# Layernorm, gated linear-scan attention and ternary-weight FFN with a residual sum

A Trainium2 kernel in raw Bass for eight cores, and a series of changes to it. Each change is traced through the code, then its result is given.

Each core handles one sequence of 4096 tokens. A first loop of 64 steps (8 token blocks by 8 feature slices) multiplies the normalised, transposed tokens by three bf16 weight matrices, applies sigmoid and tanh on the scalar engine, scans along tokens on the vector engine and stores the result in `scr_hT`. A second loop of 32 token tiles by 8 slots runs gate and up matmuls against ternary fp8 weights, quantises `H`, transposes it into the two `qT` buffers, and interleaves `down` calls through the table `place`. Each `down` scales its PSUM bank by `bc`, a broadcast row of per-token scales, adds the scan result and the residual, and stores to `out`. Order comes from hand-built semaphores: each `Line` records one queue, `do` and `dma` return tokens, and `need` turns tokens into waits.

## The reference

~~~python
import numpy as np
import jax
import jax.numpy as jnp
def _softmax(x, axis=-1):
    return jax.nn.softmax(x, axis=axis)
def _gelu(x):
    return jax.nn.gelu(x, approximate=True)
def _silu(x):
    return jax.nn.silu(x)
def _sigmoid(x):
    return jax.nn.sigmoid(x)
def _layernorm(x, axis=-1, eps=1e-5):
    m = jnp.mean(x, axis=axis, keepdims=True)
    v = jnp.var(x, axis=axis, keepdims=True)
    return (x - m) / jnp.sqrt(v + eps)
def _scatter_add(tgt, idx, src, axis=0):
    return tgt.at[idx].add(src)
def _segment_sum(src, seg, n):
    return jax.ops.segment_sum(src, seg, n)
kernel_name = 'mk_prb_d1_jaxref_1024_896dfb'
def setup_inputs(seed: int = 0):
    np.random.seed(seed)
    _w = jnp.asarray
    def _L0_attn_setup():
        import jax, jax.numpy as jnp
        import numpy as np
        D_MODEL = 1024
        B, S = (4, 4096)
        def _linear_scan(x_scan, a):
            def combine(l, r):
                al, xl = l
                ar, xr = r
                return (al * ar, ar * xl + xr)
            _, h = jax.lax.associative_scan(combine, (a, x_scan), axis=1)
            return h
        key = jax.random.key(seed)
        ks = jax.random.split(key, 4)
        scale = 1.0 / np.sqrt(D_MODEL)
        return {'x': jax.random.normal(ks[0], (B, S, D_MODEL), dtype=jnp.float32), 'Wg': jax.random.normal(ks[1], (D_MODEL, D_MODEL), dtype=jnp.float32) * scale, 'bg': jnp.zeros((D_MODEL,), dtype=jnp.float32), 'Wv': jax.random.normal(ks[2], (D_MODEL, D_MODEL), dtype=jnp.float32) * scale, 'bv': jnp.zeros((D_MODEL,), dtype=jnp.float32), 'Wd': jax.random.normal(ks[3], (D_MODEL, D_MODEL), dtype=jnp.float32) * scale, 'bd': jnp.ones((D_MODEL,), dtype=jnp.float32)}
    _L0_attn_in = _L0_attn_setup()
    def _L0_ffn_setup():
        import jax, jax.numpy as jnp
        import numpy as np
        HIDDEN = 1024
        INNER = 4096
        def _weight_quant(w):
            scale = 1.0 / jnp.clip(jnp.mean(jnp.abs(w)), 1e-05)
            wq = jnp.clip(jnp.round(w * scale), -1.0, 1.0) / scale
            return w + jax.lax.stop_gradient(wq - w)
        def _act_quant(x):
            scale = 127.0 / jnp.clip(jnp.max(jnp.abs(x), axis=-1, keepdims=True), 1e-05)
            xq = jnp.clip(jnp.round(x * scale), -128.0, 127.0) / scale
            return x + jax.lax.stop_gradient(xq - x)
        def _bitlinear(x, w):
            return jnp.einsum('bsi,oi->bso', _act_quant(x), _weight_quant(w))
        key = jax.random.key(seed)
        k0, k1, k2, k3 = jax.random.split(key, 4)
        x = jax.random.normal(k0, (4, 2048, HIDDEN), dtype=jnp.float32)
        w_gate = jax.random.normal(k1, (INNER, HIDDEN), dtype=jnp.float32) / np.sqrt(HIDDEN)
        w_up = jax.random.normal(k2, (INNER, HIDDEN), dtype=jnp.float32) / np.sqrt(HIDDEN)
        w_down = jax.random.normal(k3, (HIDDEN, INNER), dtype=jnp.float32) / np.sqrt(INNER)
        return {'x': x, 'w_gate': w_gate, 'w_up': w_up, 'w_down': w_down}
    _L0_ffn_in = _L0_ffn_setup()
    _d = {
        "L0_attn_x": _L0_attn_in["x"],
        "L0_attn_Wg": _L0_attn_in["Wg"],
        "L0_attn_bg": _L0_attn_in["bg"],
        "L0_attn_Wv": _L0_attn_in["Wv"],
        "L0_attn_bv": _L0_attn_in["bv"],
        "L0_attn_Wd": _L0_attn_in["Wd"],
        "L0_attn_bd": _L0_attn_in["bd"],
        "L0_ffn_w_gate": _L0_ffn_in["w_gate"],
        "L0_ffn_w_up": _L0_ffn_in["w_up"],
        "L0_ffn_w_down": _L0_ffn_in["w_down"],
    }
    _x0 = _d["L0_attn_x"]
    _d["L0_attn_x"] = jax.random.normal(jax.random.fold_in(jax.random.key(seed), 1), (8, 4096, 1024), dtype=_x0.dtype)
    del _x0
    return _d
def reference(L0_attn_x, L0_attn_Wg, L0_attn_bg, L0_attn_Wv, L0_attn_bv, L0_attn_Wd, L0_attn_bd, L0_ffn_w_gate, L0_ffn_w_up, L0_ffn_w_down):
    def _L0_attn_ref(x, Wg, bg, Wv, bv, Wd, bd):
        import jax, jax.numpy as jnp
        import numpy as np
        D_MODEL = 1024
        B, S = (4, 4096)
        def _linear_scan(x_scan, a):
            def combine(l, r):
                al, xl = l
                ar, xr = r
                return (al * ar, ar * xl + xr)
            _, h = jax.lax.associative_scan(combine, (a, x_scan), axis=1)
            return h
        g = jnp.einsum('bsd,de->bse', x, Wg) + bg
        v = jnp.einsum('bsd,de->bse', x, Wv) + bv
        d = jnp.einsum('bsd,de->bse', x, Wd) + bd
        x_scan = jax.nn.sigmoid(g) * jnp.tanh(v)
        a = 0.001 + 0.998 * jax.nn.sigmoid(d)
        return _linear_scan(x_scan, a)
    def _L0_ffn_ref(x, w_gate, w_up, w_down):
        import jax, jax.numpy as jnp
        import numpy as np
        HIDDEN = 1024
        INNER = 4096
        def _weight_quant(w):
            scale = 1.0 / jnp.clip(jnp.mean(jnp.abs(w)), 1e-05)
            wq = jnp.clip(jnp.round(w * scale), -1.0, 1.0) / scale
            return w + jax.lax.stop_gradient(wq - w)
        def _act_quant(x):
            scale = 127.0 / jnp.clip(jnp.max(jnp.abs(x), axis=-1, keepdims=True), 1e-05)
            xq = jnp.clip(jnp.round(x * scale), -128.0, 127.0) / scale
            return x + jax.lax.stop_gradient(xq - x)
        def _bitlinear(x, w):
            return jnp.einsum('bsi,oi->bso', _act_quant(x), _weight_quant(w))
        gate = jax.nn.silu(_bitlinear(x, w_gate))
        up = _bitlinear(x, w_up)
        return _bitlinear(gate * up, w_down)
    x = L0_attn_x
    xn = _layernorm(x, axis=-1)
    x = x + _L0_attn_ref(xn, L0_attn_Wg, L0_attn_bg, L0_attn_Wv, L0_attn_bv, L0_attn_Wd, L0_attn_bd) + _L0_ffn_ref(xn, L0_ffn_w_gate, L0_ffn_w_up, L0_ffn_w_down)
    return x
~~~

## The kernel

This version passes the check below.

~~~python
import numpy as np
import concourse.bass as bass
import concourse.mybir as mybir
from concourse.bass_utils import run_bass_kernel_spmd
from contextlib import ExitStack
F32 = mybir.dt.float32
BF16 = mybir.dt.bfloat16
FP8 = mybir.dt.float8e4
I32 = mybir.dt.int32
AF = mybir.ActivationFunctionType
OP = mybir.AluOpType
AX = mybir.AxisListType
MAGIC = 12582912.0
RSQRT_SEED = 1597463007.0
T_TOK = 4096
D = 1024
INNER = 4096
TB = 512
NB = T_TOK // TB
NT = T_TOK // 128
EPS = 1e-5
SB0 = 16512
A0 = SB0
B0 = A0 + 32768
C0 = B0 + 32768
D0 = C0 + 32768
E0 = D0 + 65536
class Sem:
    def __init__(self, name):
        self.name = name
        self.h = None
        self.n = 0
class Line:
    def __init__(self, sem):
        self.sem = sem
        self.code = []
        self.passed = {}
    def need(self, toks):
        for tok in toks:
            if tok is None:
                continue
            sem, val = tok
            if self.passed.get(sem.name, 0) < val:
                self.passed[sem.name] = val
                self.code.append(lambda e, _s=sem, _v=val: e.wait_ge(_s.h, _v))
    def do(self, build, *toks):
        self.need(toks)
        sem = self.sem
        sem.n += 1
        self.code.append(lambda e, _b=build, _s=sem: _b(e).then_inc(_s.h, 1))
        return (sem, sem.n)
    def plain(self, build, *toks):
        self.need(toks)
        self.code.append(lambda e, _b=build: _b(e))
    def dma(self, sem, build, *toks):
        self.need(toks)
        sem.n += 16
        self.code.append(lambda e, _b=build, _s=sem: _b(e).then_inc(_s.h, 16))
        return (sem, sem.n)
    def run(self, e):
        for f in self.code:
            f(e)
def build_program():
    nc = bass.Bass("TRN2", target_bir_lowering=False)
    d_x = nc.dram_tensor("x", [T_TOK, D], F32, kind="ExternalInput").ap()
    d_xT = nc.dram_tensor("xT", [NB, 8, 128, TB], F32, kind="ExternalInput").ap()
    d_wa = nc.dram_tensor("wattn", [24, 128, 1024], F32, kind="ExternalInput").ap()
    d_w = [nc.dram_tensor(n, [16, 128, 2048], F32, kind="ExternalInput").ap()
           for n in ("wgate", "wup", "wdown")]
    d_bias = nc.dram_tensor("biasT", [128, 24], F32, kind="ExternalInput").ap()
    d_cst = nc.dram_tensor("consts", [128, 4], F32, kind="ExternalInput").ap()
    d_ones = nc.dram_tensor("ones", [128, 128], F32, kind="ExternalInput").ap()
    d_out = nc.dram_tensor("out", [NB, 8, 128, TB], F32, kind="ExternalOutput").ap()
    d_dp = nc.dram_tensor("scr_dp", [NB, 4, 128], F32, kind="Internal").ap()
    d_hT = nc.dram_tensor("scr_hT", [NB, 8, 128, TB], F32, kind="Internal").ap()
    es = ExitStack()
    def at(name, shape, dt, off):
        return nc.alloc_sbuf_tensor_at(name, shape, dt, offset=off)
    with es:
        Wq = [at("Wgq", [128, 16384 * 2], FP8, A0), at("Wuq", [128, 16384 * 2], FP8, B0),
              at("Wdq", [128, 16384 * 2], FP8, C0)]
        wa_stage = [at(f"wast{j}", [128, 1024], F32, C0 + j * 4096) for j in range(8)]
        wq_stage = [at(f"wqst{j}", [128, 2048], F32, C0 + j * 8192) for j in range(4)]
        wq_stage16 = [at(f"wqsh{j}", [128, 2048], BF16, C0 + j * 8192) for j in range(4)]
        wd_stage = [at(f"wdst{j}", [128, 2048], F32, D0 + 32768 + j * 8192) for j in range(4)]
        wd_stage16 = [at(f"wdsh{j}", [128, 2048], BF16, D0 + 32768 + j * 8192) for j in range(4)]
        Wa = at("Wa", [128, 24 * 1024], BF16, D0)
        xnT = [at(f"xnT{j}", [128, 8, TB], BF16, D0 + 49152 + j * 8192) for j in range(2)]
        qT = [at(f"qT{j}", [128, 32, TB], BF16, D0 + j * 32768) for j in range(2)]
        o = E0
        xs_off = [o, o + 4096]
        o += 8192
        tr = [at(f"tr{j}", [128, 1024], BF16, o + j * 2048) for j in range(3)]
        o += 6144
        xqT_off = o
        xqT = [at(f"xqT{j}", [128, 8, 128], BF16, o + j * 2048) for j in range(2)]
        o += 4096
        hx = [at(f"hx{j}", [128, TB], F32, o + j * 2048) for j in range(4)]
        xt = hx[2:4]
        o += 8192
        bc_off = o
        bc = at("bc", [128, TB], F32, o)
        o += 2048
        H_off = o
        H = at("H", [128, INNER], F32, o)
        o += 16384
        xin = [at("xin0", [128, D], F32, xs_off[0]), at("xin1", [128, D], F32, xs_off[1]),
               at("xin2", [128, D], F32, H_off + 8192), at("xin3", [128, D], F32, H_off + 12288)]
        sg = [at("sg0", [128, TB], F32, H_off), at("sg1", [128, TB], F32, H_off + 2048)]
        th = [at("th0", [128, TB], F32, H_off + 4096), at("th1", [128, TB], F32, xqT_off + 2048)]
        sd = [at("sd0", [128, TB], F32, H_off + 6144), at("sd1", [128, TB], F32, bc_off)]
        sm = {"o": o}
        def small(name, cols, dt=F32):
            t = at(name, [128, cols], dt, sm["o"])
            sm["o"] += -(-cols * 4 // 32) * 32
            return t
        ones = small("ones_sb", 128)
        dps = small("dps", NT)
        bias = small("bias", 24)
        cst = small("cst", 4)
        carry = small("carry", 8)
        mv = at("mv", [128, NT, 2], F32, sm["o"])
        sm["o"] += NT * 8
        rstd = small("rstd", NT)
        bn = at("bn", [128, 4, 12], F32, sm["o"])
        sm["o"] += 192
        ve = small("ve", 4)
        n1 = small("n1", 4)
        n2 = small("n2", 4)
        acc = small("acc", 48)
        wsc = small("wsc", 24)
        dx = small("dx", 4)
        q_s = small("q_s", 16)
        dpall = small("dpall", NT)
        assert sm["o"] <= 229344, sm["o"]
        pb = [nc.alloc_psum_tensor(f"pb{j}", [128, 512], F32) for j in range(8)]
        sems = {}
        def sem(name):
            s = Sem(name)
            s.h = es.enter_context(nc.semaphore(name))
            sems[name] = s
            return s
        G = sem("G")
        pe, dve, act = Line(sem("PE_s")), Line(sem("DVE_s")), Line(sem("ACT_s"))
        sp, pool = Line(None), Line(None)
        XL = [sem(f"XL{j}") for j in range(4)]
        WL = [sem(f"WL{j}") for j in range(8)]
        UL = [sem(f"UL{j}") for j in range(4)]
        DL = [sem(f"DL{j}") for j in range(4)]
        TR = [sem(f"TR{j}") for j in range(3)]
        HS = [sem(f"HS{j}") for j in range(4)]
        HL = [sem(f"HL{j}") for j in range(2)]
        XT = [sem(f"XT{j}") for j in range(2)]
        OS = [sem(f"OS{j}") for j in range(2)]
        DP, BC = sem("DP"), sem("BC")
        C_MAGIC = cst[:, 0:1]
        C_NMAGIC1 = cst[:, 1:2]
        for dst, src in ((cst, d_cst), (bias, d_bias), (ones, d_ones)):
            act.dma(G, lambda e, o=dst, i=src: e.dma_start(out=o[:], in_=i))
        consts_in = (G, G.n)
        ring = {"n": 0, "free": [None, None, None]}
        def turn(fill, out_ap, *out_free):
            j = ring["n"] % 3
            ring["n"] += 1
            full = fill(tr[j], ring["free"][j])
            tok = sp.dma(TR[j], lambda e, o=out_ap, i=tr[j]: e.dma_start_transpose(o, i[:]),
                         full, *out_free)
            ring["free"][j] = tok
            return tok
        x_free = [None] * 4
        x_full = {}
        xnT_full = {}
        xnT_free = {}
        def load_x(i, j):
            x_full[i] = sp.dma(XL[j], lambda e, o=xin[j], i_=d_x[i * 128:(i + 1) * 128, :]:
                               e.dma_start(out=o[:], in_=i_), x_free[j])
        bn_done = {}
        def stats(i, j):
            t = i % 4
            a = dve.do(lambda e, o=bn[:, t, 0:6], i_=xin[j][:, 0:512]: e.bn_stats(o, i_), x_full[i])
            b = dve.do(lambda e, o=bn[:, t, 6:12], i_=xin[j][:, 512:1024]: e.bn_stats(o, i_))
            bn_done[i] = dve.do(lambda e, o=mv[:, i, :], i_=bn[:, t, :]: e.bn_aggr(o, i_), a, b)
        rstd_done = {}
        def newton(b):
            var4 = mv[:, 4 * b:4 * b + 4, 1]
            y = rstd[:, 4 * b:4 * b + 4]
            yi = y.bitcast(I32)
            t = dve.do(lambda e: e.tensor_scalar(ve[:], var4, EPS, None, OP.add), bn_done[4 * b + 3])
            t = dve.do(lambda e: e.tensor_scalar(n1[:].bitcast(I32), ve[:].bitcast(I32), 1, None, OP.logical_shift_right), t)
            t = dve.do(lambda e: e.tensor_scalar(yi, n1[:].bitcast(I32), -1.0, RSQRT_SEED, OP.mult, OP.add), t)
            for _ in range(3):
                t = dve.do(lambda e: e.tensor_tensor(n1[:], y, y, OP.mult), t)
                t = dve.do(lambda e: e.scalar_tensor_tensor(n2[:], n1[:], -0.5, ve[:], OP.mult, OP.mult), t)
                t = dve.do(lambda e: e.scalar_tensor_tensor(y, n2[:], 1.5, y, OP.add, OP.mult), t)
            rstd_done[b] = t
        def norm(i, j):
            b, t = divmod(i, 4)
            def fill(tile, free):
                tok = dve.do(lambda e, o=tile, i_=xin[j], m=mv[:, i, 0:1], r=rstd[:, i:i + 1]:
                             e.tensor_scalar(o[:], i_[:], m, r, OP.subtract, OP.mult),
                             rstd_done[b], free)
                x_free[j] = tok
                return tok
            tok = turn(fill, xnT[b % 2][:, :, t * 128:(t + 1) * 128], xnT_free.get(b - 2))
            xnT_full.setdefault(b, []).append(tok)
        wa_full = {}
        wa_free = {}
        wa_cast = {}
        def load_wa(t):
            wa_full[t] = sp.dma(WL[t % 8], lambda e, o=wa_stage[t % 8], i_=d_wa[t]:
                                e.dma_start(out=o[:], in_=i_), wa_free.get(t - 8))
        def cast_wa(t):
            m, mat = divmod(t, 3)
            dst, src = Wa[:, t * 1024:(t + 1) * 1024], wa_stage[t % 8]
            if mat == 0 or (mat == 2 and m % 2):
                tok = act.do(lambda e: e.activation(dst, src[:], AF.Copy, bias=0.0, scale=1.0), wa_full[t])
            else:
                tok = dve.do(lambda e: e.tensor_copy(dst, src[:]), wa_full[t])
            wa_free[t] = tok
            wa_cast[t] = tok
        visits = [(0, 0, u) for u in range(16)] + [(1, 0, u) for u in range(16)]
        visits += [(0, 1, u) for u in range(16)] + [(1, 1, u) for u in range(16)]
        visits += [(2, 0, u) for u in range(16)]
        n_c = len(visits)
        visits += [(2, 1, u) for u in range(16)]
        v_full = {}
        v_done = {}
        sc_done = {}
        wq_done = {0: {}, 1: {}, 2: {}}
        abs_done = {}
        def stage_of(v):
            return (wq_stage[v % 4], wq_stage16[v % 4], UL[v % 4]) if v < n_c else \
                (wd_stage[v % 4], wd_stage16[v % 4], DL[v % 4])
        def load_visit(v, *toks):
            mat, _, u = visits[v]
            buf, _, s = stage_of(v)
            free = v_done.get(v - 4) if v != n_c and (v < n_c or v >= n_c + 4) else None
            v_full[v] = sp.dma(s, lambda e: e.dma_start(out=buf[:], in_=d_w[mat][u]), free, *toks)
        def visit(v):
            mat, second, u = visits[v]
            buf, half, _ = stage_of(v)
            c = 8 * mat
            if not second:
                tok = act.do(lambda e, a=acc[:, mat * 16 + u:mat * 16 + u + 1]:
                             e.activation(buf[:], buf[:], AF.Abs, bias=0.0, scale=1.0, accum_out=a), v_full[v])
                v_done[v] = tok
                abs_done[mat] = tok
                return
            dst = Wq[mat][:, u * 2048:(u + 1) * 2048]
            if u % 2 == 0:
                tok = dve.do(lambda e, s=wsc[:, c + 3:c + 4]:
                             e.tensor_scalar(dst, buf[:], s, None, OP.is_lt, saturate=False),
                             v_full[v], sc_done[mat])
                tok = dve.do(lambda e, s=wsc[:, c + 2:c + 3]:
                             e.scalar_tensor_tensor(dst, buf[:], s, dst, OP.is_gt, OP.subtract, saturate=False), tok)
            else:
                tok = act.do(lambda e, s=wsc[:, c:c + 1]:
                             e.activation(buf[:], buf[:], AF.Identity, bias=C_MAGIC, scale=s),
                             v_full[v], sc_done[mat])
                tok = act.do(lambda e: e.activation(half[:], buf[:], AF.Relu, bias=C_NMAGIC1, scale=1.0), tok)
                tok = dve.do(lambda e: e.tensor_scalar(dst, half[:], 2.0, -1.0, OP.min, OP.add, saturate=False), tok)
            v_done[v] = tok
            wq_done[mat][u] = tok
        misc_free = {"t": None}
        def mean_sum(mat):
            return dve.do(lambda e, o=wsc[:, 8 * mat + 5:8 * mat + 6], i=acc[:, mat * 16:mat * 16 + 16]:
                          e.tensor_reduce(o, i, AX.X, OP.add), abs_done[mat])
        def mean_bcast(mat, tok):
            return pe.do(lambda e, r=wsc[:, 8 * mat + 5:8 * mat + 6]:
                         e.matmul(pb[7][:, 0:1], ones[:], r, start=True, stop=True), tok, misc_free["t"])
        def mean_scales(mat, tok):
            c = 8 * mat
            col = [wsc[:, c + k:c + k + 1] for k in range(6)]
            t = dve.do(lambda e: e.tensor_scalar(col[4], pb[7][:, 0:1], 1.0 / (D * INNER), EPS, OP.mult, OP.max), tok)
            misc_free["t"] = t
            t = dve.do(lambda e: e.reciprocal(col[0], col[4]), t)
            t = dve.do(lambda e: e.reciprocal(col[1], col[0]), t)
            t = dve.do(lambda e: e.tensor_scalar(col[2], col[1], 0.5, None, OP.mult), t)
            sc_done[mat] = dve.do(lambda e: e.tensor_scalar(col[3], col[1], -0.5, None, OP.mult), t)
        xq_full = {}
        xq_scale = {}
        xqT_free = {}
        def ffn_x1(i):
            j = i % 2
            x = xin[j]
            s = [q_s[:, k:k + 1] for k in range(4)]
            t = dve.do(lambda e, m=mv[:, i, 0:1], r=rstd[:, i:i + 1]:
                       e.tensor_scalar(x[:], x[:], m, r, OP.subtract, OP.mult), x_full[i])
            t = dve.do(lambda e: e.tensor_reduce(s[0], x[:], AX.X, OP.max, apply_absolute_value=True), t)
            t = dve.do(lambda e: e.tensor_scalar(s[1], s[0], EPS, None, OP.max), t)
            t2 = dve.do(lambda e: e.reciprocal(s[2], s[1]), t)
            ts = dve.do(lambda e: e.tensor_scalar(s[3], s[2], 127.0, None, OP.mult), t2)
            xq_scale[i] = dve.do(lambda e, o=dx[:, 2 * j:2 * j + 1], w=wsc[:, 1:2]:
                                 e.tensor_scalar(o, s[1], 1.0 / 127.0, w, OP.mult, OP.mult),
                                 sc_done[0], silu_done.get(i - 2))
            xq_scale[i] = dve.do(lambda e, o=dx[:, 2 * j + 1:2 * j + 2], w=wsc[:, 9:10]:
                                 e.tensor_scalar(o, s[1], 1.0 / 127.0, w, OP.mult, OP.mult), sc_done[1])
            xq_round[i] = act.do(lambda e: e.activation(x[:], x[:], AF.Identity, bias=C_MAGIC, scale=s[3]), ts)
        xq_round = {}
        silu_done = {}
        def ffn_x2(i):
            j = i % 2
            def fill(tile, free):
                tok = dve.do(lambda e, o=tile: e.tensor_scalar(o[:], xin[j][:], -MAGIC, None, OP.add),
                             xq_round[i], free)
                x_free[j] = tok
                return tok
            xq_full[i] = turn(fill, xqT[j][:], xqT_free.get(i - 2) if i > 1 else scan_done.get(63))
        load_x_order = [(0, j) for j in range(4)]
        for i, j in load_x_order:
            load_x(j, j)
        n_wa = {"n": 0}
        def load_wa_to(n):
            while n_wa["n"] < min(n, 24):
                load_wa(n_wa["n"])
                n_wa["n"] += 1
        load_wa_to(8)
        act.need([consts_in])
        pe.need([consts_in])
        t0 = dve.do(lambda e: e.memset(carry[:], 0.0))
        carry_tok = [t0] * 8
        for j in range(4):
            stats(j, j)
        newton(0)
        for j in range(4):
            norm(j, j)
        for t in range(6):
            cast_wa(t)
        bank_free = [None] * 8
        h_free = [None] * 4
        h_stored = {}
        scan_done = {}
        step_rel = {}
        nv = {"load": 0, "done": 0}
        def loads_to(n):
            while nv["load"] < min(n, n_c):
                v = nv["load"]
                load_visit(v, *([wa_free[16 + 2 * v], wa_free[17 + 2 * v]] if v < 4 else []))
                nv["load"] += 1
        def visits_to(n):
            while nv["done"] < min(n, n_c):
                loads_to(nv["done"] + 1)
                visit(nv["done"])
                nv["done"] += 1
                loads_to(nv["done"] + 4)
        mean_tok = {}
        for b in range(NB):
            for m in range(8):
                s = 8 * b + m
                base = 3 * (s % 2)
                if b == 0:
                    load_wa_to(8 + 3 * (m + 1))
                if b == 0 and m == 1:
                    for j in range(4):
                        load_x(4 + j, j)
                toks = []
                for mat in range(3):
                    t = 3 * m + mat
                    bank = pb[base + mat]
                    pe.need([bank_free[base + mat]])
                    if m == 0 and mat == 0:
                        pe.need(xnT_full[b])
                    if b == 0:
                        pe.need([wa_cast[t]])
                    for k in range(8):
                        def mm(e, l=Wa[:, t * 1024 + k * 128:t * 1024 + (k + 1) * 128],
                               r=xnT[b % 2][:, k, :], o=bank[:], k=k):
                            return e.matmul(o, l, r, start=(k == 0), stop=(k == 7))
                        if k < 7:
                            pe.plain(mm)
                        else:
                            toks.append(pe.do(mm))
                if m == 7:
                    xnT_free[b] = toks[2]
                p = s % 2
                fr = scan_done.get(s - 2)
                a1 = act.do(lambda e, o=sg[p], i=pb[base], c=bias[:, m:m + 1]:
                            e.activation(o[:], i[:], AF.Sigmoid, bias=c, scale=1.0), toks[0], fr)
                a2 = act.do(lambda e, o=th[p], i=pb[base + 1], c=bias[:, 8 + m:9 + m]:
                            e.activation(o[:], i[:], AF.Tanh, bias=c, scale=1.0), toks[1])
                a3 = act.do(lambda e, o=sd[p], i=pb[base + 2], c=bias[:, 16 + m:17 + m]:
                            e.activation(o[:], i[:], AF.Sigmoid, bias=c, scale=1.0), toks[2])
                bank_free[base], bank_free[base + 1], bank_free[base + 2] = a1, a2, a3
                a4 = act.do(lambda e, o=sd[p]: e.activation(o[:], o[:], AF.Copy, bias=0.001, scale=0.998), a3)
                hj = s % 4
                d1 = dve.do(lambda e, o=sg[p], i=th[p]: e.tensor_tensor(o[:], o[:], i[:], OP.mult), a2)
                d2 = dve.do(lambda e, o=hx[hj], a=sd[p], i=sg[p], c=carry[:, m:m + 1]:
                            e.tensor_tensor_scan(o[:], a[:], i[:], c, OP.mult, OP.add),
                            a4, d1, h_free[hj], carry_tok[m])
                scan_done[s] = d2
                carry_tok[m] = dve.do(lambda e, o=carry[:, m:m + 1], i=hx[hj][:, TB - 1:TB]:
                                      e.tensor_copy(o, i), d2)
                h_free[hj] = h_stored[(b, m)] = sp.dma(
                    HS[hj], lambda e, o=d_hT[b, m], i=hx[hj]: e.dma_start(out=o, in_=i[:]), carry_tok[m])
                if b == 0 and m < 6:
                    for t in range(3 * (m + 2), 3 * (m + 3)):
                        cast_wa(t)
                n, late = b + 1, 3 if b == 0 else 0
                if n < NB:
                    if m - late in (0, 1):
                        for j in (2 * (m - late), 2 * (m - late) + 1):
                            stats(4 * n + j, j)
                    if m - late == 2:
                        newton(n)
                    if m - late in (2, 3):
                        for j in (2 * (m - late) - 4, 2 * (m - late) - 3):
                            norm(4 * n + j, j)
                if m - late == 4 and b + 2 < NB:
                    for j in range(4):
                        load_x(4 * (b + 2) + j, j)
                if m == 4 and b + 2 == NB:
                    load_x(0, 0)
                    load_x(1, 1)
                if s == 7:
                    loads_to(4)
                if s >= 8:
                    visits_to((s - 7) * 64 // 54)
                for mat in (0, 1):
                    if mat in abs_done and mat not in mean_tok and nv["done"] >= 16 * (mat + 1):
                        mean_tok[mat] = [s, mean_sum(mat), None]
                    if mat in mean_tok and mat not in sc_done and s == mean_tok[mat][0] + 1:
                        mean_scales(mat, mean_bcast(mat, mean_tok[mat][1]))
                if s == 58:
                    ffn_x1(0)
                if s == 59:
                    ffn_x2(0)
        visits_to(64)
        attn_done = (pe.sem, pe.sem.n)
        h_w = {}
        q_done = {}
        stt_done = {}
        qT_full = {}
        down_done = {}
        ev_done = {}
        bc_tok = {"full": None, "free": None}
        dp_done = {}
        last_scan = scan_done[63]
        def quant_scales(i):
            s = [q_s[:, 4 + k:5 + k] for k in range(8)]
            t = dve.do(lambda e: e.tensor_reduce(s[2], H[:, 3072:4096], AX.X, OP.max, apply_absolute_value=True),
                       stt_done[(i, 7)])
            t = dve.do(lambda e: e.tensor_reduce(s[3], q_s[:, 4:7], AX.X, OP.max), t)
            t = dve.do(lambda e: e.tensor_scalar(s[4], s[3], EPS, None, OP.max), t)
            t2 = dve.do(lambda e: e.reciprocal(s[5], s[4]), t)
            t2 = dve.do(lambda e: e.tensor_scalar(s[6], s[5], 127.0, None, OP.mult), t2)
            dp_done[i] = dve.do(lambda e, o=dpall[:, i:i + 1], w=wsc[:, 17:18]:
                                e.tensor_scalar(o, s[4], 1.0 / 127.0, None, OP.mult), t)
            return t2
        def quant_round(i, pc, tok):
            hp = H[:, pc * 1024:(pc + 1) * 1024]
            q_done[(i, pc, 0)] = act.do(lambda e: e.activation(hp, hp, AF.Identity, bias=C_MAGIC, scale=q_s[:, 10:11]),
                                        tok)
        def quant_turn(i, pc):
            b, t = divmod(i, 4)
            hp = H[:, pc * 1024:(pc + 1) * 1024]
            def fill(tile, free):
                tok = dve.do(lambda e, o=tile: e.tensor_scalar(o[:], hp, -MAGIC, None, OP.add),
                             q_done[(i, pc, 0)], free)
                q_done[(i, pc, 1)] = tok
                return tok
            free = down_done.get((b - 2, 7)) if b >= 2 else (attn_done if b == 0 else v_done[n_c + 15])
            more = [v_done[n_c + k] for k in range(12, 16)] if b == 1 else []
            tok = turn(fill, qT[b % 2][:, pc * 8:(pc + 1) * 8, t * 128:(t + 1) * 128], free, *more)
            qT_full.setdefault(b, []).append(tok)
        def down_scale(b):
            cols = slice(4 * b, 4 * b + 4)
            t = dve.do(lambda e, w=wsc[:, 17:18]: e.tensor_scalar(dps[:, cols], dpall[:, cols], w, None, OP.mult),
                       dp_done[4 * b + 3], sc_done[2])
            t = sp.dma(DP, lambda e: e.dma_start(out=d_dp[b].rearrange("t p -> p t"), in_=dps[:, cols], allow_slow_non_contiguous=True), t)
            row = d_dp[b].rearrange("(o t) p -> o (t p)", o=1).to_broadcast([128, TB])
            bc_tok["full"] = sp.dma(BC, lambda e: e.dma_start(out=bc[:], in_=row), t, bc_tok["free"], last_scan)
        gcount = {"load": 0, "done": 0}
        hx_full = {}
        hx_free = [h_stored[(7, 4)], h_stored[(7, 5)]]
        xt_free = [h_stored[(7, 6)], h_stored[(7, 7)]]
        def load_hx(g):
            b, m = divmod(g, 8)
            j = g % 2
            t1 = sp.dma(HL[j], lambda e: e.dma_start(out=hx[j][:], in_=d_hT[b, m]), hx_free[j], h_stored[(b, m)])
            t2 = sp.dma(XT[j], lambda e: e.dma_start(out=xt[j][:], in_=d_xT[b, m]), xt_free[j])
            hx_full[g] = (t1, t2)
        def down(g, bank):
            b, m = divmod(g, 8)
            j = g % 2
            pe.need([bank_free[bank]])
            if m == 0:
                pe.need(qT_full[b])
            if g < 8:
                pe.need([wq_done[2][2 * m], wq_done[2][2 * m + 1]])
            for c in range(32):
                def mm(e, l=Wq[2][:, (m * 32 + c) * 128:(m * 32 + c + 1) * 128], r=qT[b % 2][:, c, :],
                       o=pb[bank][:], c=c):
                    return e.matmul(o, l, r, start=(c == 0), stop=(c == 31))
                if c < 31:
                    pe.plain(mm)
                else:
                    down_done[(b, m)] = pe.do(mm)
            a = dve.do(lambda e: e.tensor_tensor(hx[j][:], hx[j][:], xt[j][:], OP.add), *hx_full[g])
            t = dve.do(lambda e: e.tensor_tensor(xt[j][:], pb[bank][:], bc[:], OP.mult),
                       down_done[(b, m)], bc_tok["full"], a)
            bank_free[bank] = t
            bc_tok["free"] = t
            t = dve.do(lambda e: e.tensor_tensor(hx[j][:], hx[j][:], xt[j][:], OP.add), t)
            xt_free[j] = t
            hx_free[j] = sp.dma(OS[j], lambda e: e.dma_start(out=d_out[b, m], in_=hx[j][:]), t)
            if g + 2 < 64:
                load_hx(g + 2)
        load_hx(0)
        load_hx(1)
        place = {}
        for g in range(64):
            b, m = divmod(g, 8)
            if b == 0:
                place[(5 * 8 + 1 + 3 * m)] = g
            elif b < 6:
                place[(4 * (b + 1) + m // 2) * 8 + 3 + 4 * (m % 2)] = g
            elif b == 6 and m < 6:
                place[(28 + m // 2) * 8 + 3 + 4 * (m % 2)] = g
        wv = {"load": n_c, "done": n_c}
        pair = 0
        qtok = None
        for i in range(NT):
            if i + 2 < NT:
                load_x(i + 2, i % 2)
            for s in range(8):
                sl = 8 * i + s
                pg, pu = 2 * (sl % 3), 2 * (sl % 3) + 1
                for mat, bank in ((0, pg), (1, pu)):
                    pe.need([bank_free[bank]])
                    if s == 0 and mat == 0:
                        pe.need([xq_full[i]])
                    if i == 0:
                        pe.need([wq_done[mat][2 * s], wq_done[mat][2 * s + 1]])
                    for k in range(8):
                        def mm(e, l=xqT[i % 2][:, k, :], r=Wq[mat][:, (s * 8 + k) * 512:(s * 8 + k + 1) * 512],
                               o=pb[bank][:], k=k):
                            return e.matmul(o, l, r, start=(k == 0), stop=(k == 7))
                        if k < 7:
                            pe.plain(mm)
                        else:
                            tok = pe.do(mm)
                    if mat == 0:
                        g_tok = tok
                    else:
                        u_tok = tok
                if s == 7:
                    xqT_free[i] = u_tok
                if i > 0 and s == 0:
                    quant_round(i - 1, 0, qtok)
                    quant_round(i - 1, 1, None)
                    quant_turn(i - 1, 0)
                    quant_turn(i - 1, 1)
                if i > 0 and s == 1:
                    quant_round(i - 1, 2, None)
                    quant_turn(i - 1, 2)
                if i > 0 and s == 2:
                    quant_round(i - 1, 3, None)
                    quant_turn(i - 1, 3)
                hs = H[:, s * 512:(s + 1) * 512]
                free = q_done[(i - 1, s // 2, 1)] if i > 0 else last_scan
                a = act.do(lambda e, o=hs, p=pb[pg], c=dx[:, 2 * (i % 2):2 * (i % 2) + 1]:
                           e.activation(o, p[:], AF.Silu, bias=0.0, scale=c), g_tok, free, xq_scale[i])
                bank_free[pg] = a
                if s == 7:
                    silu_done[i] = a
                t = dve.do(lambda e, o=hs, p=pb[pu], c=dx[:, 2 * (i % 2) + 1:2 * (i % 2) + 2]:
                           e.scalar_tensor_tensor(o, p[:], c, o, OP.mult, OP.mult), a, u_tok)
                bank_free[pu] = t
                stt_done[(i, s)] = t
                if s == 4:
                    dve.do(lambda e: e.tensor_reduce(q_s[:, 4:5], H[:, 0:2048], AX.X, OP.max,
                                                     apply_absolute_value=True), stt_done[(i, 3)])
                if s == 6:
                    dve.do(lambda e: e.tensor_reduce(q_s[:, 5:6], H[:, 2048:3072], AX.X, OP.max,
                                                     apply_absolute_value=True), stt_done[(i, 5)])
                if s == 7:
                    qtok = quant_scales(i)
                if i + 1 < NT and s == 2:
                    ffn_x1(i + 1)
                if i + 1 < NT and s == 3:
                    ffn_x2(i + 1)
                if i < 2:
                    visits_to(64 + sl + 1)
                if sl == 17:
                    mw = mean_sum(2)
                if sl == 18:
                    mean_scales(2, mean_bcast(2, mw))
                    for v in range(n_c, n_c + 4):
                        load_visit(v, attn_done)
                if 20 <= sl < 36:
                    v = n_c + sl - 20
                    visit(v)
                    if v + 4 < n_c + 16:
                        load_visit(v + 4)
                if i == 4 and s == 7:
                    down_scale(0)
                if i >= 8 and i % 4 == 0 and s == 0:
                    down_scale(i // 4 - 1)
                if sl in place:
                    down(place[sl], 6)
        i = NT - 1
        quant_round(i, 0, qtok)
        for pc in range(1, 4):
            quant_round(i, pc, None)
        for pc in range(4):
            quant_turn(i, pc)
        down(54, 6)
        down(55, 0)
        down_scale(NB - 1)
        for m in range(8):
            down(56 + m, (1, 2, 3, 4, 5, 6, 0, 1)[m])
        for j in range(2):
            sp.need([(OS[j], OS[j].n)])
        block = es.enter_context(nc.Block())
        @block.sync
        def _(e):
            sp.run(e)
        @block.gpsimd
        def _(e):
            pool.run(e)
        @block.vector
        def _(e):
            dve.run(e)
        @block.scalar
        def _(e):
            act.run(e)
        @block.tensor
        def _(e):
            pe.run(e)
    return nc
_NC_CACHE = {}
def kernel(L0_attn_x, L0_attn_Wg, L0_attn_bg, L0_attn_Wv, L0_attn_bv,
           L0_attn_Wd, L0_attn_bd, L0_ffn_w_gate, L0_ffn_w_up, L0_ffn_w_down):
    f = np.float32
    x = np.ascontiguousarray(np.asarray(L0_attn_x, dtype=f))
    B = x.shape[0]
    wa = np.stack([np.asarray(w, f).reshape(8, 128, 8, 128) for w in (L0_attn_Wg, L0_attn_Wv, L0_attn_Wd)])
    wa = np.ascontiguousarray(wa.transpose(3, 0, 2, 1, 4)).reshape(24, 128, 1024)
    bias = np.concatenate([np.asarray(v, f).reshape(8, 128).T for v in (L0_attn_bg, L0_attn_bv, L0_attn_bd)], axis=1)
    def gate_up(w):
        w = np.asarray(w, f).reshape(8, 512, 2, 4, 128)
        return np.ascontiguousarray(w.transpose(0, 2, 4, 3, 1)).reshape(16, 128, 2048)
    wd = np.asarray(L0_ffn_w_down, f).reshape(8, 128, 2, 16, 128)
    wd = np.ascontiguousarray(wd.transpose(0, 2, 4, 3, 1)).reshape(16, 128, 2048)
    cst = np.zeros((128, 4), f)
    cst[:, 0] = MAGIC
    cst[:, 1] = -(MAGIC - 1.0)
    common = dict(wattn=wa, wgate=gate_up(L0_ffn_w_gate), wup=gate_up(L0_ffn_w_up), wdown=wd,
                  biasT=np.ascontiguousarray(bias), consts=cst, ones=np.ones((128, 128), f))
    if "nc" not in _NC_CACHE:
        _NC_CACHE["nc"] = build_program()
    nc = _NC_CACHE["nc"]
    in_maps = []
    for b in range(B):
        xT = np.ascontiguousarray(x[b].reshape(NB, TB, 8, 128).transpose(0, 2, 3, 1))
        in_maps.append(dict(x=np.ascontiguousarray(x[b]), xT=xT, **common))
    res = run_bass_kernel_spmd(nc, in_maps, core_ids=list(range(B)))
    outs = [np.asarray(r["out"], f).transpose(0, 3, 1, 2).reshape(T_TOK, D) for r in res.results]
    return np.stack(outs, axis=0)
~~~

## The check

Each version is built for the chip and then run in the instruction-level simulator with its race detector on. The run must end, and the outputs must be finite and agree with the reference within bounds. A version can fail by a data race (a PSUM bank conflict among them), a semaphore race, a deadlock, NaN or inf, wrong values, a read of memory that it has not written, or a refusal by the build. The simulator fills memory that was never written with NaN and refuses most reads of bytes that still belong to an earlier tile.

## Change 1, to the kernel above

~~~diff
--- before.py
+++ after.py
@@ -466,9 +466,13 @@
             cols = slice(4 * b, 4 * b + 4)
             t = dve.do(lambda e, w=wsc[:, 17:18]: e.tensor_scalar(dps[:, cols], dpall[:, cols], w, None, OP.mult),
                        dp_done[4 * b + 3], sc_done[2])
-            t = sp.dma(DP, lambda e: e.dma_start(out=d_dp[b].rearrange("t p -> p t"), in_=dps[:, cols], allow_slow_non_contiguous=True), t)
+            dp_stored[b] = pool.dma(DP, lambda e: e.dma_start(out=d_dp[b].rearrange("t p -> p t"), in_=dps[:, cols],
+                                                              allow_slow_non_contiguous=True), t)
+        def down_scale_in(b):
             row = d_dp[b].rearrange("(o t) p -> o (t p)", o=1).to_broadcast([128, TB])
-            bc_tok["full"] = sp.dma(BC, lambda e: e.dma_start(out=bc[:], in_=row), t, bc_tok["free"], last_scan)
+            bc_tok["full"] = pool.dma(BC, lambda e: e.dma_start(out=bc[:], in_=row),
+                                      dp_stored[b], bc_tok["free"], last_scan)
+        dp_stored = {}
         gcount = {"load": 0, "done": 0}
         hx_full = {}
         hx_free = [h_stored[(7, 4)], h_stored[(7, 5)]]
@@ -511,11 +515,11 @@
         for g in range(64):
             b, m = divmod(g, 8)
             if b == 0:
-                place[(5 * 8 + 1 + 3 * m)] = g
+                place[5 * 8 + 5 + 3 * m] = g
             elif b < 6:
-                place[(4 * (b + 1) + m // 2) * 8 + 3 + 4 * (m % 2)] = g
+                place[4 * (b + 1) * 8 + 7 + 4 * m] = g
             elif b == 6 and m < 6:
-                place[(28 + m // 2) * 8 + 3 + 4 * (m % 2)] = g
+                place[28 * 8 + 7 + 4 * m] = g
         wv = {"load": n_c, "done": n_c}
         pair = 0
         qtok = None
@@ -594,11 +598,15 @@
                         load_visit(v + 4)
                 if i == 4 and s == 7:
                     down_scale(0)
+                    down_scale_in(0)
                 if i >= 8 and i % 4 == 0 and s == 0:
                     down_scale(i // 4 - 1)
+                if i >= 8 and i % 4 == 0 and s == 4:
+                    down_scale_in(i // 4 - 1)
                 if sl in place:
                     down(place[sl], 6)
         i = NT - 1
+        down_scale(NB - 1)
         quant_round(i, 0, qtok)
         for pc in range(1, 4):
             quant_round(i, pc, None)
@@ -606,7 +614,7 @@
             quant_turn(i, pc)
         down(54, 6)
         down(55, 0)
-        down_scale(NB - 1)
+        down_scale_in(NB - 1)
         for m in range(8):
             down(56 + m, (1, 2, 3, 4, 5, 6, 0, 1)[m])
         for j in range(2):
~~~

The change splits `down_scale` into a store of `dps` and a later broadcast load, `down_scale_in`, issues both on the gpsimd queue, and places most `down` calls later. Two things are to be checked: whether every `down` of a block is emitted after its own `down_scale_in` and before the next block's, and whether each `qT` buffer's `down_done` token is recorded before `quant_turn` looks it up for reuse.

Slots are `sl = 8 * i + s`. `down_scale_in(0)` is emitted at slot 39, and block 0's calls sit at 45 + 3m, so 45 to 66. For b from 1 to 6, `s == 4` at i = 4(b + 1) puts `down_scale_in(b)` at slot 32(b + 1) + 4. Blocks 1 to 5 run from 32(b + 1) + 7 to 32(b + 2) + 3, one slot before the next reload; block 0's 66 precedes the reload at 68. Block 6 runs from 231 to 251, then `down(54, 6)` and `down(55, 0)`, and only then `down_scale_in(NB - 1)`. Each load waits on `dp_stored[b]`, on `last_scan` and on `bc_tok["free"]`, the last multiply if there has been one, so every block meets its own scales. The stores read separate columns of `dps`.

`quant_turn` for block b's first tile is emitted at i = 4b + 1, `s == 0`, slot 32b + 8. `down_done[(b - 2, 7)]` is recorded at slot 32b + 3, or at 66 against 72 for b = 2. The token exists, so the transpose waits for the last matmul reading that `qT` buffer.

Verdict: it passes the check.

Result: the version passed the check.

## Change 2, on top of change 1

~~~diff
--- before.py
+++ after.py
@@ -515,11 +515,11 @@
         for g in range(64):
             b, m = divmod(g, 8)
             if b == 0:
-                place[5 * 8 + 5 + 3 * m] = g
+                place[(5 * 8 + 1 + 3 * m)] = g
             elif b < 6:
-                place[4 * (b + 1) * 8 + 7 + 4 * m] = g
+                place[(4 * (b + 1) + m // 2) * 8 + 3 + 4 * (m % 2)] = g
             elif b == 6 and m < 6:
-                place[28 * 8 + 7 + 4 * m] = g
+                place[(28 + m // 2) * 8 + 3 + 4 * (m % 2)] = g
         wv = {"load": n_c, "done": n_c}
         pair = 0
         qtok = None
~~~

The change restores the earlier `place` slots for the `down` calls while keeping the split `down_scale` and `down_scale_in` on the gpsimd queue. Two things are to be checked: whether each block's first `down` is emitted after the `down_scale_in` that fills `bc` for that block, and whether `qT_full[b]` already lists all of the block's `quant_turn` transposes when that `down` is emitted.

`down_scale_in(b)` for b from 1 to 6 is emitted at `s == 4` of i = 4(b + 1), which is slot 32(b + 1) + 4. The restored table puts block b's calls at 32(b + 1) + 3 + 4m, so m = 0 falls at 32(b + 1) + 3, one slot before that load. At this point `bc_tok["full"]` still names the load for block b - 1, and the multiply in `down` waits on that one. The later reload waits on `bc_tok["free"]`, which is this very multiply, so the order is fixed: the first `down` of each of these blocks always reads the preceding block's row. Block 0 escapes, with its load at 39 and its first call at 41.

`quant_turn` for tile 4b + 3 finishes with pc = 3 at i = 4b + 4, `s == 2`, slot 32(b + 1) + 2. All 16 tokens (4 tiles by 4 quarters) are in `qT_full[b]` before the first `down`, so the matmul operands are right.

The fault is in the scales alone: in blocks 1 to 6, output features 0 to 127 are multiplied by the scale of the token 512 places earlier, which gives wrong values.

Verdict: it gives wrong values.

Result: the version gave wrong values.

~~~text
output 0 (8, 4096, 1024): relative error 3.711e-02 (under 2e-2 is asked for); farthest at (0, 812, 106): 8.408971786499023 for 1.1597561836242676
~~~

## Change 3, to the kernel above

~~~diff
--- before.py
+++ after.py
@@ -511,11 +511,11 @@
         for g in range(64):
             b, m = divmod(g, 8)
             if b == 0:
-                place[(5 * 8 + 1 + 3 * m)] = g
+                place[5 * 8 + 5 + 3 * m] = g
             elif b < 6:
-                place[(4 * (b + 1) + m // 2) * 8 + 3 + 4 * (m % 2)] = g
+                place[4 * (b + 1) * 8 + 7 + 4 * m] = g
             elif b == 6 and m < 6:
-                place[(28 + m // 2) * 8 + 3 + 4 * (m % 2)] = g
+                place[28 * 8 + 7 + 4 * m] = g
         wv = {"load": n_c, "done": n_c}
         pair = 0
         qtok = None
~~~

The change moves most `down` calls to later slots in `place` and leaves `down_scale`, which both stores `dps` and reloads `bc`, where it was. Two things are to be checked: whether the last `down` of each block is emitted before `down_scale` reloads `bc` for the next block, and whether `down_done[(b - 2, 7)]` is recorded before `quant_turn` refills that `qT` buffer.

`down_scale(b + 1)` is emitted at i = 4(b + 2), `s == 0`, slot 32(b + 2), and its second DMA overwrites `bc`. The new table puts blocks 1 to 5 at 32(b + 1) + 7 + 4m: m = 6 falls at 32(b + 1) + 31, before that reload, but m = 7 falls at 32(b + 2) + 3, three slots after it. Block 0 has the same shape, with m = 6 at 63, the reload at 64 and m = 7 at 66.

The reload waits on `bc_tok["free"]`, the multiply of m = 6, and then replaces `bc_tok["full"]`. The multiply of m = 7 waits on the new token. All accesses are ordered, yet the last call of blocks 0 to 5 reads the next block's row, so features 896 to 1023 are scaled by the token 512 places later.

The `qT` reuse holds. `quant_turn` for block b's first tile comes at slot 32b + 8, while `down_done[(b - 2, 7)]` is recorded at 32b + 3, or at 66 against 72 for b = 2. Only the scales are wrong, and they make the output values wrong.

Verdict: it gives wrong values.

Result: the version gave wrong values.

~~~text
output 0 (8, 4096, 1024): relative error 3.610e-02 (under 2e-2 is asked for); farthest at (0, 680, 910): -7.681539058685303 for 0.030781269073486328
~~~
